# A change to a kernel

A Trainium2 kernel in raw Bass. Each change is traced through the code before it is run; then its result is given, and at the end why.

## The reference

~~~python
import numpy as np
import jax
import jax.numpy as jnp
def _softmax(x, axis=-1):
    return jax.nn.softmax(x, axis=axis)
def _gelu(x):
    return jax.nn.gelu(x, approximate=True)
def _silu(x):
    return jax.nn.silu(x)
def _sigmoid(x):
    return jax.nn.sigmoid(x)
def _layernorm(x, axis=-1, eps=1e-5):
    m = jnp.mean(x, axis=axis, keepdims=True)
    v = jnp.var(x, axis=axis, keepdims=True)
    return (x - m) / jnp.sqrt(v + eps)
def _scatter_add(tgt, idx, src, axis=0):
    return tgt.at[idx].add(src)
def _segment_sum(src, seg, n):
    return jax.ops.segment_sum(src, seg, n)
kernel_name = 'mk_adj_resnorm_d1_adj_512_8ec49c'
def setup_inputs(seed: int = 0):
    np.random.seed(seed)
    _w = jnp.asarray
    def _rec_inputs():
        import jax
        import jax.numpy as jnp
        _gk = jax.random.key(seed)
        x = -0.0002928 + 1 * jax.random.normal(jax.random.fold_in(_gk, 1), (8, 2048, 512), jnp.float32)
        _a = jax.random.bernoulli(jax.random.fold_in(_gk, 2), 0.00390625, (8, 2048, 2048))
        adj = _a.astype(jnp.int32)
        return x, adj
    x, adj = _rec_inputs()
    def _L0_gnn_setup():
        import jax, jax.numpy as jnp
        import numpy as np
        ALPHA = 0.2
        def _leaky(x):
            return jnp.where(x >= 0, x, ALPHA * x)
        key = jax.random.key(seed)
        k1, k2, k3, k4 = jax.random.split(key, 4)
        B, N, F_in, F_out = (4, 2048, 512, 512)
        h = jax.random.normal(k1, (B, N, F_in), dtype=jnp.float32)
        W = jax.random.normal(k2, (F_in, F_out), dtype=jnp.float32) * 0.05
        a = jax.random.normal(k3, (2 * F_out, 1), dtype=jnp.float32) * 0.05
        adj = jax.random.randint(k4, (B, N, N), 0, 2, dtype=jnp.int32)
        return {'h': h, 'W': W, 'a': a, 'adj': adj}
    _L0_gnn_all = _L0_gnn_setup()
    _L0_gnn_in = {k: v for k, v in _L0_gnn_all.items() if k in ('W', 'a', )}
    del _L0_gnn_all
    return {
        "x": x,
        "adj": adj,
        "L0_gnn_W": _L0_gnn_in["W"],
        "L0_gnn_a": _L0_gnn_in["a"],
    }
def reference(x, adj, L0_gnn_W, L0_gnn_a):
    import jax
    import jax.numpy as jnp
    def _L0_gnn_ref(h, W, a, adj):
        import jax, jax.numpy as jnp
        import numpy as np
        ALPHA = 0.2
        def _leaky(x):
            return jnp.where(x >= 0, x, ALPHA * x)
        F_out = W.shape[1]
        Wh = jnp.matmul(h, W)
        Wh_sg = jax.lax.stop_gradient(Wh)
        a1 = a[:F_out, 0]
        a2 = a[F_out:, 0]
        s_i = Wh_sg @ a1
        s_j = Wh_sg @ a2
        e = _leaky(s_i[:, :, None] + s_j[:, None, :])
        e = jnp.where(adj > 0, e, jnp.float32(-9000000000000000.0))
        attention = jax.nn.softmax(e, axis=1)
        h_prime = jnp.einsum('bij,bjf->bif', attention, Wh)
        return _leaky(h_prime)
    x = _layernorm(x + _L0_gnn_ref(x, L0_gnn_W, L0_gnn_a, adj), axis=-1)
    return x
_drawn_inputs = setup_inputs
def setup_inputs(seed=0):
    import zlib
    import numpy as np
    out = dict(_drawn_inputs(seed))
    spreads = {}
    factors = {}
    for name, (base, spread) in spreads.items():
        noise = np.random.default_rng([zlib.crc32(name.encode()), seed]).standard_normal(out[name].shape)
        drawn = base * np.exp(spread * noise) if base else spread * noise
        out[name] = jnp.asarray(drawn.astype(out[name].dtype))
    for name, factor in factors.items():
        out[name] = (out[name] * factor).astype(out[name].dtype)
    return out
~~~

## The kernel

This version passes the check below. Parts that the changes do not touch are left out, as marked.

~~~python
import concourse.bass as bass
from concourse import mybir
from contextlib import ExitStack
def graph_attention_resnorm(nc, x, adj, w, a, out):
    f32, f16, bf16, i32 = mybir.dt.float32, mybir.dt.float16, mybir.dt.bfloat16, mybir.dt.int32
    ALU, ACT, AX = mybir.AluOpType, mybir.ActivationFunctionType, mybir.AxisListType
    P = 128
    B, N, D = x.shape
    KT = D // P
    STEPS = N // P
    GT = 4
    GROUPS = STEPS // GT
    IT = STEPS // GT
    PAIR = 2
# ... lines 15 to 22 stand in the diff
    MASKED = -float(2 ** 53)
    SHIFT = 10.0
    TOP = float(2 ** 14)
    TINY = 1e-30
    CAST, TURN, RECT, SCORE, SPLIT = 8, 6, 6, 5, 4
    x_rows = x.rearrange("b (t p) d -> b t p d", p=P)
    out_rows = out.rearrange("b (t p) d -> b p t d", p=P)
    adj_rows = adj.rearrange("b (t p) j -> b p t j", p=P)
    w_rows = w.rearrange("(t p) f -> p t f", p=P)
    a_rows = a.rearrange("(s f) o -> s (f o)", s=2)
    ctx = ExitStack()
    with ctx:
        def sb(name, shape, dt=f32):
            return ctx.enter_context(nc.sbuf_tensor(name, shape, dt))
        def pb(name, shape, dt=f32):
            return ctx.enter_context(nc.psum_tensor(name, shape, dt))
        def sem(name):
            return ctx.enter_context(nc.semaphore(name))
        adj_sb = sb("adj_sb", [P, RING, CR, PAIR * P], i32)
        mask = sb("mask", [P, 2, STEPS, PAIR * P], bf16)
        score = sb("score", [P, 2, N])
        prob_hi = sb("prob_hi", [P, 2 * GT, N], f16)
        prob_lo = sb("prob_lo", [P, 2 * GT, N], f16)
        val_hi = sb("val_hi", [P, 2 * GT, D], f16)
# ... lines 47 to 55 stand in the diff
        w_lo = sb("w_lo", [P, KT, D], f16)
        wa = sb("wa", [P, 2, D])
        si = sb("si", [P, N])
        si_next = sb("si_next", [P, N])
        diag = sb("diag", [P, GT, P])
        ident = sb("ident", [P, P])
        ident_b = sb("ident_b", [P, P], bf16)
        ones = sb("ones", [P, P])
        junk_d = sb("junk_d", [P, 2, D], bf16)
        junk_a = sb("junk_a", [P, 2, D], bf16)
        s1 = sb("s1", [P, STEPS])
        s2_next = sb("s2_next", [P, STEPS])
# ... lines 68 to 74 stand in the diff
        negm = sb("negm", [P, 2])
# ... lines 76 to 86 stand in the diff
        turned = pb("turned", [P, N], bf16)
        proj = pb("proj", [P, D])
        aux = pb("aux", [P, D])
        main = [pb(f"main{k}", [P, D]) for k in range(IT)]
# ... lines 91 to 99 stand in the diff
        setup_act = sem("setup_act")
        setup_pe = sem("setup_pe")
        cast_done = sem("cast_done")
        turn_done = sem("turn_done")
        score_done = sem("score_done")
        rect_done = sem("rect_done")
        leaky_done = sem("leaky_done")
        negm_done = sem("negm_done")
        exp_done = sem("exp_done")
# ... lines 109 to 113 left out
        xlo_done = sem("xlo_done")
# ... lines 115 to 120 left out
        hrect_done = sem("hrect_done")
        hscaled_done = sem("hscaled_done")
        hleaky_done = sem("hleaky_done")
        resid_done = sem("resid_done")
        bn_part = sem("bn_part")
        bn_done = sem("bn_done")
        rstd_part = sem("rstd_part")
        rstd_done = sem("rstd_done")
        norm_done = sem("norm_done")
        sums_vec = sem("sums_vec")
        sums_act = sem("sums_act")
        diag_done = sem("diag_done")
        spread_done = sem("spread_done")
        spread_read = sem("spread_read")
        scale_part = sem("scale_part")
        scale_done = sem("scale_done")
        switched = sem("switched")
# ... lines 138 to 140 left out
        LEAD = {s.name: 1 for s in (hleaky_done, main_done, bn_done, hscaled_done, rstd_part, norm_done, resid_done)}
        LEAD.update({s.name: 16 for s in stored})
        def lead(eng, *sems):
            for s in sems:
                eng.sem_inc(s, LEAD[s.name])
        def wait(eng, s, b, per_batch, count):
            v = b * per_batch + count + (LEAD.get(s.name, 0) if per_batch else 0)
            if not isinstance(v, int) or v > 0:
                eng.wait_ge(s, v)
        def part(eng):
            eng.sem_inc(passed, 1)
# ... lines 152 to 182 stand in the diff
                        k = CS * pt + c
                        r, ck = pt // PAIR, CS * (pt % PAIR) + c
                        wait(sp, cast_done, pb_, CS * STEPS, k - RING + 1)
                        part(sp)
                        sp.dma_start(
                            adj_sb[:, k % RING, :, :],
                            adj_rows[pb_, :, CR * ck:CR * ck + CR, r * PAIR * P:(r + 1) * PAIR * P],
                        ).then_inc(adj_in[k % RING], 16)
                if real(b, l, TURN):
                    pb_, pt = place(b, l + TURN)
# ... lines 193 to 219 stand in the diff
            nc.gpsimd.memset(ident[:, :], 0.0).then_inc(const_made, 1)
            nc.gpsimd.memset(ones[:, :], 1.0).then_inc(const_made, 1)
            nc.gpsimd.memset(half[:, :], -0.5).then_inc(const_made, 1)
            pool.wait_ge(const_made, 3)
            nc.gpsimd.affine_select(out=ident[:, :], in_=ident[:, :], compare_op=ALU.not_equal, fill=1.0,
                                    base=0, pattern=[[-1, P]], channel_multiplier=1).then_inc(const_made, 1)
# ... lines 226 to 256 stand in the diff
            lead(act, hscaled_done)
            act.wait_ge(setup_vec, 7)
            nc.scalar.activation(w_scaled, w_sb, ACT.Copy, scale=wscale).then_inc(setup_act, 1)
            act.wait_ge(setup_act, 1)
            nc.scalar.activation(w_hi[:, :, :], w_scaled, ACT.Copy).then_inc(setup_act, 1)
            for s in range(2):
# ... lines 263 to 271 stand in the diff
                    last = nc.scalar.activation(diag[:, t, :], ident[:, :], ACT.Copy, scale=s1[:, GT * k + t:GT * k + t + 1])
                last.then_inc(diag_done, 1)
            def take_spread(b, k):
# ... lines 275 to 281 stand in the diff
                wait(act, plo_done, pb_, STEPS, pt - 1)
                wait(act, switched, pb_, 1, 1)
                nc.scalar.activation(score[:, pt % 2, :], si[:, :], ACT.Relu, bias=s2[:, pt:pt + 1],
                                     scale=RISE).then_inc(rect_done, 1)
            def exponential(b, l):
                pb_, pt = place(b, l + SCORE)
                q = pt % 2
                wait(act, score_done, pb_, STEPS, pt + 1)
                nc.scalar.activation(negm[:, q:q + 1], peak[:, q:q + 1], ACT.Copy, scale=-1.0, bias=SHIFT).then_inc(negm_done, 1)
                wait(act, negm_done, pb_, STEPS, pt + 1)
                wait(act, inv_done, pb_, STEPS, pt - 1)
                nc.scalar.activation(score[:, q, :], score[:, q, :], ACT.Exp, bias=negm[:, q:q + 1],
                                     accum_out=colsum[:, q:q + 1]).then_inc(exp_done, 1)
            def split_prob(b, l):
                pb_, pt = place(b, l + SPLIT)
                wait(act, exp_done, pb_, STEPS, pt + 1)
                wait(act, main_done, pb_, IT * STEPS, IT * GT * (pt // GT - 1))
                nc.scalar.activation(prob_hi[:, pt % (2 * GT), :], score[:, pt % 2, :], ACT.Copy).then_inc(phi_done, 1)
            def split_value(b, l):
                pb_, pt = place(b, l + SPLIT)
                wait(act, inv_done, pb_, STEPS, pt + 1)
                wait(act, proj_done, pb_, STEPS, pt + 1)
                nc.scalar.activation(val_hi[:, pt % (2 * GT), :], proj[:, :], ACT.Copy,
                                     scale=inv[:, pt % 2:pt % 2 + 1]).then_inc(vhi_done, 1)
            def split_x(b, l):
# ... lines 307 to 359 stand in the diff
                diagonals(0, k)
                take_spread(0, k)
            diagonal_of_max(0)
            run(act, step)
        @block.tensor
        def _(pe):
            def spread(n):
                return nc.tensor.matmul(aux[:, 0:n], ones[:, :], diag[:, 0:n // P, :], start=True, stop=True)
            lead(pe, main_done)
# ... lines 369 to 377 left out
            def spread_sums(b, k):
                wait(pe, diag_done, b, GROUPS + 1, k + 1)
                spread(P if k == GROUPS else GT * P).then_inc(spread_done, 1)
            def turn_mask(b, l):
                pb_, pt = place(b, l + TURN)
# ... lines 383 to 388 left out
            def turn_x(b, l):
                pb_, pt = place(b, l + SCORE)
                wait(pe, x_in[pt % 2], pb_, 16 * STEPS // 2, 16 * (pt // 2 + 1))
                wait(pe, xlo_done, pb_, STEPS, pt)
                for k in range(KT):
                    last = nc.tensor.transpose(aux[:, k * P:(k + 1) * P], x_sb[:, pt % 2, k * P:(k + 1) * P], ident[:, :])
                last.then_inc(xt_done, 1)
            def project(b, l):
                pb_, pt = place(b, l + SPLIT)
                wait(pe, xlo_done, pb_, STEPS, pt + 1)
                wait(pe, vlo_done, pb_, STEPS, pt)
                terms = [(xt_hi, w_hi), (xt_hi, w_lo), (xt_lo, w_hi)]
                for k in range(KT):
                    for n, (l_, r_) in enumerate(terms):
                        last = nc.tensor.matmul(proj[:, :], l_[:, pt % 2, k * P:(k + 1) * P], r_[:, k, :],
                                                start=(k == 0 and n == 0), stop=(k == KT - 1 and n == 2))
                last.then_inc(proj_done, 1)
# ... lines 406 to 412 stand in the diff
                    wait(pe, freed_act, b, STEPS, IT * l + k - IT + 1)
                else:
                    wait(pe, freed_vec, b, (GROUPS - 1) * STEPS, IT + IT * l + k - IT + 1 - STEPS)
                for j in range(GT):
                    if it == 0:
                        wait(pe, plo_done, b, STEPS, GT * g + j + 1)
                        wait(pe, vlo_done, b, STEPS, GT * g + j + 1)
                    ph = prob_hi[:, first + j, it * P:(it + 1) * P]
                    pl = prob_lo[:, first + j, it * P:(it + 1) * P]
                    nc.tensor.matmul(main[k][:, :], ph, val_hi[:, first + j, :], start=(j == 0), stop=False)
                    nc.tensor.matmul(main[k][:, :], ph, val_lo[:, first + j, :], start=False, stop=False)
# ... lines 424 to 452 stand in the diff
            run(pe, step)
        @block.vector
        def _(dve):
            dve.sem_inc(freed_vec, IT)
            lead(dve, bn_done, norm_done)
            dve.wait_ge(start_in, 32)
            nc.vector.tensor_reduce(wmax, w_sb, AX.XY, ALU.max, apply_absolute_value=True).then_inc(setup_vec, 1)
            dve.wait_ge(const_made, 5)
            dve.wait_ge(setup_vec, 1)
            nc.vector.tensor_scalar(diag[:, 0, :], ident[:, :], wmax, None, ALU.mult).then_inc(setup_vec, 1)
            dve.wait_ge(setup_pe, 1)
            nc.vector.reduce_max(wtop, aux[:, 0:P], AX.X).then_inc(setup_vec, 1)
            dve.wait_ge(setup_vec, 3)
            nc.vector.tensor_scalar(wtop, wtop, TINY, None, ALU.max).then_inc(setup_vec, 1)
            dve.wait_ge(setup_vec, 4)
            nc.vector.tensor_scalar(wunit, wtop, 1.0 / TOP ** 2, None, ALU.mult).then_inc(setup_vec, 1)
            nc.vector.reciprocal(winv, wtop).then_inc(setup_vec, 1)
            dve.wait_ge(setup_vec, 6)
            nc.vector.tensor_scalar(wscale, winv, TOP, None, ALU.mult).then_inc(setup_vec, 1)
            for s in range(2):
                for k in range(KT):
                    wait(dve, wa_part, 0, 0, s * KT + k - 1)
                    nc.vector.tensor_tensor_reduce(
                        out=junk_d[:, k % 2, :], in0=w_sb[:, k, :], in1=a_sb[:, s, :], scale=1.0, scalar=0.0,
                        op0=ALU.mult, op1=ALU.add, accum_out=wacol[:, s * KT + k:s * KT + k + 1]).then_inc(wa_part, 1)
            dve.wait_ge(wa_part, 2 * KT)
            for s in range(2):
                if s:
                    dve.wait_ge(setup_pe, 2)
                for k in range(KT):
                    last = nc.vector.tensor_scalar(diag[:, k, :], ident[:, :], wacol[:, s * KT + k:s * KT + k + 1],
                                                   None, ALU.mult)
                last.then_inc(setup_vec, 1)
            dve.wait_ge(setup_act, 2)
            nc.vector.tensor_tensor(w_lo[:, :, :], w_scaled, w_hi[:, :, :], ALU.subtract).then_inc(setup_vec, 1)
# ... lines 488 to 528 stand in the diff
                wait(dve, turn_done, pb_, STEPS, pt + 1)
                wait(dve, leaky_done, pb_, STEPS, pt + 1)
                part(dve)
                nc.vector.tensor_tensor_reduce(
                    out=score[:, q, :], in0=turned[:, :], in1=score[:, q, :], scale=ALPHA, scalar=-3.0e38,
                    op0=ALU.add, op1=ALU.max, accum_out=peak[:, q:q + 1]).then_inc(score_done, 1)
            def low_prob(b, l):
                pb_, pt = place(b, l + SPLIT)
                wait(dve, phi_done, pb_, STEPS, pt + 1)
# ... lines 538 to 544 stand in the diff
            def low_value(b, l):
                pb_, pt = place(b, l + SPLIT)
                wait(dve, vhi_done, pb_, STEPS, pt + 1)
                nc.vector.scalar_tensor_tensor(
                    out=val_lo[:, pt % (2 * GT), :], in0=proj[:, :], scalar=inv[:, pt % 2:pt % 2 + 1],
                    in1=val_hi[:, pt % (2 * GT), :], op0=ALU.mult, op1=ALU.subtract).then_inc(vlo_done, 1)
            def cast_mask(b, l, c):
                if real(b, l, CAST):
                    pb_, pt = place(b, l + CAST)
                    r, k, ck = pt // PAIR, CS * pt + c, CS * (pt % PAIR) + c
                    wait(dve, turn_done, pb_, STEPS, PAIR * (r - 1))
                    wait(dve, adj_in[k % RING], pb_, 16 * CS * STEPS // RING, 16 * (k // RING + 1))
                    nc.vector.tensor_scalar(mask[:, r % 2, CR * ck:CR * ck + CR, :], adj_sb[:, k % RING, :, :],
                                            0.0, MASKED, ALU.is_le, ALU.mult).then_inc(cast_done, 1)
            def low_x(b, l):
                pb_, pt = place(b, l + SCORE)
                wait(dve, xhi_done, pb_, STEPS, pt + 1)
                nc.vector.scalar_tensor_tensor(
                    out=xt_lo[:, pt % 2, :], in0=aux[:, :], scalar=xscale, in1=xt_hi[:, pt % 2, :],
                    op0=ALU.mult, op1=ALU.subtract).then_inc(xlo_done, 1)
            def add_rows(b, l, k):
                g, t = l // GT, l % GT
                it = IT * t + k
                wait(dve, main_done, b, IT * STEPS, IT * l + k + 1)
                if g == 1:
                    wait(dve, freed_act, b, STEPS, it + 1)
# ... lines 571 to 633 stand in the diff
            scales(0)
            run(dve, step)
_INS = ["x", "adj", "L0_gnn_W", "L0_gnn_a"]
def kernel(**inputs):
    import numpy as np
    import concourse.bacc as bacc
    from concourse.bass_utils import run_bass_kernel_spmd
    nc = bacc.Bacc("TRN2", target_bir_lowering=False, num_devices=1,
                   dynamic_dma_scratch_size=1024)
# ... lines 643 to 652 left out
~~~

## The check

Each version is built for the chip and then run in the instruction-level simulator with its race detector on. The run must end, and the outputs must be finite and agree with the reference within bounds. A version can fail by a data race, a semaphore race, a deadlock, NaN or inf, wrong values, a read of memory that it has not written, or a refusal by the build. The simulator fills memory that was never written with NaN and refuses most reads of bytes that still belong to an earlier tile.

## Change 1, to the kernel above

~~~diff
--- before.py
+++ after.py
@@ -15,8 +15,12 @@
     CHUNKS = 4
     CR = STEPS // CHUNKS
     CS = CHUNKS // PAIR
-    XS = 2
     RING = 4
+    SUMS = {4: (0, 1, 2), 5: (3, 4, 5), 6: (6, 7, 8), 7: (9, 10, 11), 8: (12, 13), 9: (14, 15)}
+    SPREADS = {5: 0, 6: 1, 7: 2, 9: 3, 10: 4}
+    ENDS = [(0, 1), (2, 3, 4), (5, 6, 7), (8, 9, 10), (11, 12, 13), (14, 15)]
+    END0 = STEPS - GT
+    FIRST, LAST = 4, STEPS + 4
     ALPHA = 0.2
     EPS = 1e-5
     RISE = 1 / ALPHA - 1
@@ -47,9 +51,8 @@
         val_lo = sb("val_lo", [P, 2 * GT, D], f16)
         acc = sb("acc", [P, STEPS, D])
         x_sb = sb("x_sb", [P, 2, D])
-        xstat = sb("xstat", [P, 2, D])
-        xres = sb("xres", [P, 2, D])
-        hrect = sb("hrect", [P, 2, D])
+        x_ring = sb("x_ring", [P, RING, D])
+        hrect = sb("hrect", [P, RING, D])
         xt_hi = sb("xt_hi", [P, 2, KT * P], f16)
         xt_lo = sb("xt_lo", [P, 2, KT * P], f16)
         w_hi = sb("w_hi", [P, KT, D], f16)
@@ -68,7 +71,7 @@
         s2 = sb("s2", [P, STEPS])
         l1 = sb("l1", [P, STEPS])
         small = sb("small", [P, 16])
-        l1max, xmax, xinv, xscale_next, unscale_next = (small[:, c:c + 1] for c in range(5))
+        l1max, xmax, xinv = (small[:, c:c + 1] for c in range(3))
         xscale, unscale_cur, unscale_neg, unscale_pos = (small[:, c:c + 1] for c in range(5, 9))
         wmax, wtop, winv, wscale, wunit = (small[:, c:c + 1] for c in range(9, 14))
         peak = sb("peak", [P, 2])
@@ -76,11 +79,12 @@
         colsum = sb("colsum", [P, 2])
         inv = sb("inv", [P, 2])
         wacol = sb("wacol", [P, 2 * KT])
-        bn = sb("bn", [P, IT, 6])
-        mv = sb("mv", [P, IT, 2])
-        vareps = sb("vareps", [P, IT])
-        rstd = sb("rstd", [P, IT])
-        half = sb("half", [P, IT])
+        EM = max(len(e) for e in ENDS)
+        bn = sb("bn", [P, EM, 6])
+        mv = sb("mv", [P, EM, 2])
+        vareps = sb("vareps", [P, EM])
+        rstd = sb("rstd", [P, EM])
+        half = sb("half", [P, EM])
         w_sb = acc[:, 0:KT, :]
         w_scaled = acc[:, KT:2 * KT, :]
         a_sb = acc[:, 2 * KT:2 * KT + 2, :]
@@ -91,9 +95,9 @@
         start_in = sem("start_in")
         adj_in = [sem(f"adj_in{k}") for k in range(RING)]
         x_in = [sem(f"x_in{k}") for k in range(2)]
-        xstat_in = [sem(f"xstat_in{k}") for k in range(2)]
-        xres_in = [sem(f"xres_in{k}") for k in range(2)]
-        stored = [sem(f"stored{k}") for k in range(GT)]
+        xstat_in = [sem(f"xstat_in{k}") for k in range(RING)]
+        xres_in = [sem(f"xres_in{k}") for k in range(RING)]
+        stored = [sem(f"stored{k}") for k in range(len(ENDS))]
         const_made = sem("const_made")
         setup_vec = sem("setup_vec")
         wa_part = sem("wa_part")
@@ -152,31 +156,48 @@
         def real(b, l, ahead):
             return not isinstance(b, int) or 0 <= STEPS * b + l + ahead < STEPS * B
         def run(eng, step):
-            for l in range(STEPS - CAST - 1, STEPS):
+            for l in range(STEPS - CAST - 1, LAST):
                 step(-1, l)
             with eng.Fori(0, B - 1) as b:
-                for l in range(STEPS):
+                for l in range(FIRST, LAST):
                     step(b, l)
-            for l in range(STEPS):
+            for l in range(FIRST, LAST):
                 step(B - 1, l)
         def place(b, l):
             return b + l // STEPS, l % STEPS
+        def follows(b):
+            return not isinstance(b, int) or 0 <= b < B - 1
+        def ends(b, l, after):
+            e = l - END0 - after
+            return e if 0 <= e < len(ENDS) and not (isinstance(b, int) and b < 0) else None
         @block.sync
         def _(sp):
             lead(sp, *stored)
             sp.dma_start(w_sb, w_rows).then_inc(start_in, 16)
             sp.dma_start(a_sb, a_rows.rearrange("s (o f) -> o s f", o=1).to_broadcast([P, 2, D])).then_inc(start_in, 16)
             def load_stat(b, t):
-                wait(sp, sums_vec, b, 2 * STEPS, 2 * (t - 1))
-                part(sp)
-                wait(sp, sums_act, b, STEPS, t - 1)
-                part(sp)
-                sp.dma_start(xstat[:, t % 2, :], x_rows[b, t, :, :]).then_inc(xstat_in[t % 2], 16)
+                if t < RING:
+                    if not isinstance(b, int) or b > 0:
+                        wait(sp, resid_done, b - 1, STEPS, 0)
+                        part(sp)
+                else:
+                    wait(sp, sums_vec, b, 2 * STEPS, 2 * (t - RING + 1))
+                    part(sp)
+                    wait(sp, sums_act, b, STEPS, t - RING + 1)
+                    part(sp)
+                sp.dma_start(x_ring[:, t % RING, :], x_rows[b, t, :, :]).then_inc(xstat_in[t % RING], 16)
+            def load_resid(b, t):
+                if t < RING:
+                    if follows(b):
+                        wait(sp, sums_vec, b + 1, 2 * STEPS, 2 * (STEPS - RING + t + 1))
+                        part(sp)
+                        wait(sp, sums_act, b + 1, STEPS, STEPS - RING + t + 1)
+                        part(sp)
+                else:
+                    wait(sp, resid_done, b, STEPS, t - RING + 1)
+                    part(sp)
+                sp.dma_start(x_ring[:, t % RING, :], x_rows[b, t, :, :]).then_inc(xres_in[t % RING], 16)
             def step(b, l):
-                if b != B - 1 if isinstance(b, int) else True:
-                    if not isinstance(b, int) and l < STEPS // XS or (isinstance(b, int) and b >= 0 and l < STEPS // XS):
-                        for t in range(XS * l, XS * l + XS):
-                            load_stat(b + 1, t)
                 if real(b, l, CAST + 1):
                     pb_, pt = place(b, l + CAST + 1)
                     for c in range(CS):
@@ -193,27 +214,26 @@
                     wait(sp, xt_done, pb_, STEPS, pt - 1)
                     part(sp)
                     sp.dma_start(x_sb[:, pt % 2, :], x_rows[pb_, pt, :, :]).then_inc(x_in[pt % 2], 16)
-                if isinstance(b, int) and b < 0:
-                    return
-                if l >= STEPS - GT:
-                    t = l - (STEPS - GT)
-                    for it in range(IT * t, IT * t + IT):
-                        wait(sp, resid_done, b, STEPS, max(it - 1, 0))
-                        part(sp)
-                        sp.dma_start(xres[:, it % 2, :], x_rows[b, it, :, :]).then_inc(xres_in[it % 2], 16)
-                    if t:
-                        store(b, t - 1)
-                    if t == GT - 1:
-                        store(b, t)
-            def store(b, t):
-                wait(sp, norm_done, b, STEPS, IT * t + IT)
+                if follows(b):
+                    for t in (SUMS[FIRST] if l == FIRST else ()) + SUMS.get(l + 1, ()):
+                        load_stat(b + 1, t)
+                e = ends(b, l, 0)
+                if e is not None:
+                    for t in ENDS[e]:
+                        load_resid(b, t)
+                e = ends(b, l, 2)
+                if e is not None:
+                    store(b, e)
+            def store(b, e):
+                t, n = ENDS[e][0], len(ENDS[e])
+                wait(sp, norm_done, b, STEPS, t + n)
                 part(sp)
-                sp.dma_start(out_rows[b, :, IT * t:IT * t + IT, :], acc[:, IT * t:IT * t + IT, :]).then_inc(stored[t], 16)
+                sp.dma_start(out_rows[b, :, t:t + n, :], acc[:, t:t + n, :]).then_inc(stored[e], 16)
             for t in range(STEPS):
                 load_stat(0, t)
             run(sp, step)
-            for t in range(GT):
-                sp.wait_ge(stored[t], 16 * B + LEAD[stored[t].name])
+            for e in range(len(ENDS)):
+                sp.wait_ge(stored[e], 16 * B + LEAD[stored[e].name])
         @block.gpsimd
         def _(pool):
             lead(pool, hleaky_done, rstd_part, resid_done)
@@ -226,31 +246,26 @@
             pool.wait_ge(const_made, 4)
             nc.gpsimd.tensor_copy(ident_b[:, :], ident[:, :]).then_inc(const_made, 1)
             def step(b, l):
+                e = ends(b, l, 1)
+                if e is not None:
+                    for t in ENDS[e]:
+                        wait(pool, hscaled_done, b, STEPS, t + 1)
+                        nc.gpsimd.tensor_tensor(acc[:, t, :], acc[:, t, :], hrect[:, t % RING, :], ALU.add).then_inc(hleaky_done, 1)
+                        wait(pool, hleaky_done, b, STEPS, t + 1)
+                        wait(pool, xres_in[t % RING], b, 16 * STEPS // RING, 16 * (t // RING + 1))
+                        nc.gpsimd.tensor_tensor(acc[:, t, :], acc[:, t, :], x_ring[:, t % RING, :], ALU.add).then_inc(resid_done, 1)
                 if real(b, l, RECT):
                     pb_, pt = place(b, l + RECT)
                     wait(pool, rect_done, pb_, STEPS, pt + 1)
                     nc.gpsimd.tensor_tensor(score[:, pt % 2, :], score[:, pt % 2, :], si[:, :], ALU.add).then_inc(leaky_done, 1)
-                if isinstance(b, int) and b < 0:
-                    return
-                if l >= STEPS - GT:
-                    t = l - (STEPS - GT)
-                    if t:
-                        deviations(b, t - 1)
-                    for it in range(IT * t, IT * t + IT):
-                        wait(pool, hscaled_done, b, STEPS, it + 1)
-                        nc.gpsimd.tensor_tensor(acc[:, it, :], acc[:, it, :], hrect[:, it % 2, :], ALU.add).then_inc(hleaky_done, 1)
-                        wait(pool, hleaky_done, b, STEPS, it + 1)
-                        wait(pool, xres_in[it % 2], b, 16 * STEPS // 2, 16 * (it // 2 + 1))
-                        nc.gpsimd.tensor_tensor(acc[:, it, :], acc[:, it, :], xres[:, it % 2, :], ALU.add).then_inc(resid_done, 1)
-                    if t == GT - 1:
-                        deviations(b, t)
-            def deviations(b, t):
-                wait(pool, bn_done, b, GT, t + 1)
-                part(pool)
-                nc.gpsimd.tensor_scalar(vareps[:, :], mv[:, :, 1], EPS, None, ALU.add).then_inc(rstd_part, 1)
-                wait(pool, rstd_part, b, GT, t + 1)
-                wait(pool, norm_done, b, STEPS, IT * t)
-                nc.gpsimd.tensor_tensor(rstd[:, :], vareps[:, :], half[:, :], ALU.pow).then_inc(rstd_done, 1)
+                if e is not None:
+                    n = len(ENDS[e])
+                    wait(pool, bn_done, b, len(ENDS), e + 1)
+                    part(pool)
+                    nc.gpsimd.tensor_scalar(vareps[:, 0:n], mv[:, 0:n, 1], EPS, None, ALU.add).then_inc(rstd_part, 1)
+                    wait(pool, rstd_part, b, len(ENDS), e + 1)
+                    wait(pool, norm_done, b, STEPS, ENDS[e][0])
+                    nc.gpsimd.tensor_tensor(rstd[:, 0:n], vareps[:, 0:n], half[:, 0:n], ALU.pow).then_inc(rstd_done, 1)
             run(pool, step)
         @block.scalar
         def _(act):
@@ -263,9 +278,9 @@
                 act.wait_ge(setup_pe, 2 + s)
                 nc.scalar.activation(wa[:, s, :], aux[:, :], ACT.Copy).then_inc(setup_act, 1)
             def sum_tile(b, t):
-                wait(act, xstat_in[t % 2], b, 16 * STEPS // 2, 16 * (t // 2 + 1))
+                wait(act, xstat_in[t % RING], b, 16 * STEPS // RING, 16 * (t // RING + 1))
                 wait(act, sums_act, b, STEPS, t - 1)
-                nc.scalar.activation(junk_a[:, t % 2, :], xstat[:, t % 2, :], ACT.Abs, accum_out=l1[:, t:t + 1]).then_inc(sums_act, 1)
+                nc.scalar.activation(junk_a[:, t % 2, :], x_ring[:, t % RING, :], ACT.Abs, accum_out=l1[:, t:t + 1]).then_inc(sums_act, 1)
             def diagonals(b, k):
                 wait(act, sums_vec, b, 2 * STEPS, 2 * (GT * k + GT))
                 for t in range(GT):
@@ -275,7 +290,7 @@
                 wait(act, spread_done, b, GROUPS + 1, k + 1)
                 nc.scalar.activation(si_next[:, GT * P * k:GT * P * (k + 1)], aux[:, :], ACT.Copy).then_inc(spread_read, 1)
             def diagonal_of_max(b):
-                wait(act, scale_part, b, 4, 1)
+                wait(act, scale_part, b, 3, 1)
                 nc.scalar.activation(diag[:, 0, :], ident[:, :], ACT.Copy, scale=l1max).then_inc(diag_done, 1)
             def rectify(b, l):
                 pb_, pt = place(b, l + RECT)
@@ -307,53 +322,55 @@
                 pb_, pt = place(b, l + SCORE)
                 wait(act, xt_done, pb_, STEPS, pt + 1)
                 wait(act, proj_done, pb_, STEPS, pt - 1)
+                if pt == 0:
+                    wait(act, scale_done, pb_, 1, 1)
                 nc.scalar.activation(xt_hi[:, pt % 2, :], aux[:, :], ACT.Copy, scale=xscale).then_inc(xhi_done, 1)
             def keep_first(b, it):
                 wait(act, main_done, b, IT * STEPS, it + 1)
-                wait(act, stored[it // IT], b, 16, 0)
+                wait(act, stored[next(e for e, ts in enumerate(ENDS) if it in ts)], b, 16, 0)
                 nc.scalar.activation(acc[:, it, :], main[it % IT][:, :], ACT.Copy).then_inc(freed_act, 1)
             def scale_rows(b, it):
                 wait(act, freed_vec, b, (GROUPS - 1) * STEPS, IT + (GROUPS - 2) * STEPS + it + 1)
-                wait(act, hleaky_done, b, STEPS, max(it - 1, 0))
-                if it == 0:
+                if it < RING:
+                    wait(act, hleaky_done, b, STEPS, 0)
                     wait(act, unscale_done, b, 1, 1)
-                nc.scalar.activation(hrect[:, it % 2, :], acc[:, it, :], ACT.Relu, scale=unscale_pos).then_inc(hrect_done, 1)
+                else:
+                    wait(act, hleaky_done, b, STEPS, it - RING + 1)
+                nc.scalar.activation(hrect[:, it % RING, :], acc[:, it, :], ACT.Relu, scale=unscale_pos).then_inc(hrect_done, 1)
                 wait(act, hrect_done, b, STEPS, it + 1)
                 nc.scalar.activation(acc[:, it, :], acc[:, it, :], ACT.Copy, scale=unscale_neg).then_inc(hscaled_done, 1)
             def step(b, l):
-                before = isinstance(b, int) and b < 0
-                follows = not isinstance(b, int) or 0 <= b < B - 1
-                g, t = l // GT, l % GT
-                def rows(k):
-                    if before:
-                        return
-                    if g == 0:
-                        keep_first(b, IT * t + k)
-                    if g == GROUPS - 1:
-                        scale_rows(b, IT * t + k)
+                def rows(l, k):
+                    mb, ml = place(b, l)
+                    if real(b, l, 0) and ml < GT:
+                        keep_first(mb, IT * ml + k)
                 if real(b, l, SPLIT):
                     split_prob(b, l)
-                rows(0)
+                rows(l - 1, IT - 1)
+                if follows(b) and l - 1 in SPREADS and SPREADS[l - 1] < GROUPS:
+                    take_spread(b + 1, SPREADS[l - 1])
+                if real(b, l, SCORE):
+                    exponential(b, l)
                 if real(b, l, SPLIT):
                     split_value(b, l)
-                if real(b, l, SCORE):
-                    exponential(b, l)
-                rows(1)
-                if follows and l < STEPS // XS:
-                    for q in range(XS * l, XS * l + XS):
-                        sum_tile(b + 1, q)
-                if follows and l % 2 == 0 and 2 <= l <= 2 * GROUPS:
-                    take_spread(b + 1, l // 2 - 1)
+                if real(b, l, RECT):
+                    rectify(b, l)
+                rows(l, 0)
                 if real(b, l, SCORE):
                     split_x(b, l)
-                if real(b, l, RECT):
-                    rectify(b, l)
-                rows(2)
-                if follows and l % 2 == 1 and l < 2 * GROUPS:
-                    diagonals(b + 1, l // 2)
-                if follows and l == 2 * GROUPS:
-                    diagonal_of_max(b + 1)
-                rows(3)
+                if follows(b):
+                    for t in SUMS.get(l, ()):
+                        sum_tile(b + 1, t)
+                    if SPREADS.get(l, GROUPS) < GROUPS:
+                        diagonals(b + 1, SPREADS[l])
+                    if SPREADS.get(l) == GROUPS:
+                        diagonal_of_max(b + 1)
+                rows(l, 1)
+                e = ends(b, l, 0)
+                if e is not None:
+                    for t in ENDS[e]:
+                        scale_rows(b, t)
+                rows(l, 2)
             for t in range(STEPS):
                 sum_tile(0, t)
             for k in range(GROUPS):
@@ -406,7 +423,7 @@
             def rows(b, l, k):
                 g, t = l // GT, l % GT
                 it = IT * t + k
-                first = 2 * GT * 0 + GT * (g % 2)
+                first = GT * (g % 2)
                 if g == 0 and t == 0:
                     wait(pe, freed_vec, b, (GROUPS - 1) * STEPS, k + 1)
                 elif g == 0 or (g == 1 and t == 0):
@@ -424,29 +441,25 @@
                     last = nc.tensor.matmul(main[k][:, :], pl, val_hi[:, first + j, :], start=False, stop=(j == GT - 1))
                 last.then_inc(main_done, 1)
             def step(b, l):
-                before = isinstance(b, int) and b < 0
-                follows = not isinstance(b, int) or 0 <= b < B - 1
+                makes = real(b, l, 0)
+                mb, ml = place(b, l)
                 if real(b, l, SPLIT):
                     project(b, l)
-                if follows and l % 2 == 0 and 2 <= l <= 2 * GROUPS:
-                    spread_sums(b + 1, l // 2 - 1)
-                if not before:
-                    rows(b, l, 0)
-                if follows and l == 2 * GROUPS + 1:
-                    spread_sums(b + 1, GROUPS)
+                if real(b, l, SCORE):
+                    if follows(b) and l - 1 in SPREADS:
+                        wait(pe, spread_read, b + 1, GROUPS + 1, SPREADS[l - 1] + 1)
+                    turn_x(b, l)
+                if makes:
+                    rows(mb, ml, 0)
                 if real(b, l, TURN):
                     turn_mask(b, l)
-                if not before:
-                    rows(b, l, 1)
-                if follows and l % 2 == 0 and 2 <= l <= 2 * GROUPS:
-                    wait(pe, spread_read, b + 1, GROUPS + 1, l // 2)
-                if follows and l == 2 * GROUPS + 1:
-                    wait(pe, spread_read, b + 1, GROUPS + 1, GROUPS + 1)
-                if real(b, l, SCORE):
-                    turn_x(b, l)
-                if not before:
-                    rows(b, l, 2)
-                    rows(b, l, 3)
+                for k in range(1, IT):
+                    if makes:
+                        rows(mb, ml, k)
+                if follows(b) and l in SPREADS:
+                    pb_, pt = place(b, l + SCORE)
+                    wait(pe, xlo_done, pb_, STEPS, pt + 1)
+                    spread_sums(b + 1, SPREADS[l])
             for k in range(GROUPS + 1):
                 spread_sums(0, k)
                 wait(pe, spread_read, 0, GROUPS + 1, k + 1)
@@ -488,41 +501,37 @@
             dve.wait_ge(setup_vec, 10)
             dve.wait_ge(setup_act, 4)
             def sum_tile(b, t):
-                wait(dve, xstat_in[t % 2], b, 16 * STEPS // 2, 16 * (t // 2 + 1))
+                wait(dve, xstat_in[t % RING], b, 16 * STEPS // RING, 16 * (t // RING + 1))
                 for side, sums in enumerate((s1, s2_next)):
                     wait(dve, sums_vec, b, 2 * STEPS, 2 * t + side - 1 if t else 0)
                     nc.vector.tensor_tensor_reduce(
-                        out=junk_d[:, side, :], in0=xstat[:, t % 2, :], in1=wa[:, side, :], scale=1.0, scalar=0.0,
+                        out=junk_d[:, side, :], in0=x_ring[:, t % RING, :], in1=wa[:, side, :], scale=1.0, scalar=0.0,
                         op0=ALU.mult, op1=ALU.add, accum_out=sums[:, t:t + 1]).then_inc(sums_vec, 1)
             def largest_sum(b):
                 wait(dve, sums_act, b, STEPS, STEPS)
                 nc.vector.reduce_max(l1max, l1[:, :], AX.X).then_inc(scale_part, 1)
-            def scales(b):
-                wait(dve, spread_done, b, GROUPS + 1, GROUPS + 1)
-                nc.vector.reduce_max(xmax, aux[:, 0:P], AX.X).then_inc(spread_read, 1)
-                wait(dve, spread_read, b, GROUPS + 1, GROUPS + 1)
-                nc.vector.tensor_scalar(xmax, xmax, TINY, None, ALU.max).then_inc(scale_part, 1)
-                wait(dve, scale_part, b, 4, 2)
-                nc.vector.reciprocal(xinv, xmax).then_inc(scale_part, 1)
-                nc.vector.tensor_scalar(unscale_next, xmax, wunit, None, ALU.mult).then_inc(scale_part, 1)
-                wait(dve, scale_part, b, 4, 4)
-                nc.vector.tensor_scalar(xscale_next, xinv, TOP, None, ALU.mult).then_inc(scale_done, 1)
             def take_unscale(b):
                 wait(dve, hscaled_done, b, STEPS, 0)
                 nc.vector.tensor_scalar(unscale_neg, unscale_cur, ALPHA, None, ALU.mult)
                 nc.vector.tensor_scalar(unscale_pos, unscale_cur, 1 - ALPHA, None, ALU.mult).then_inc(unscale_done, 1)
-            def switch(b):
-                wait(dve, leaky_done, b, STEPS, 0)
+            def scales(b):
+                wait(dve, spread_done, b, GROUPS + 1, GROUPS + 1)
                 wait(dve, xhi_done, b, STEPS, 0)
                 wait(dve, xlo_done, b, STEPS, 0)
                 wait(dve, unscale_done, b, 1, 0)
-                wait(dve, scale_done, b, 1, 1)
+                nc.vector.reduce_max(xmax, aux[:, 0:P], AX.X).then_inc(spread_read, 1)
                 wait(dve, spread_read, b, GROUPS + 1, GROUPS + 1)
+                nc.vector.tensor_scalar(xmax, xmax, TINY, None, ALU.max).then_inc(scale_part, 1)
+                wait(dve, scale_part, b, 3, 2)
+                nc.vector.reciprocal(xinv, xmax).then_inc(scale_part, 1)
+                nc.vector.tensor_scalar(unscale_cur, xmax, wunit, None, ALU.mult)
+                wait(dve, scale_part, b, 3, 3)
+                nc.vector.tensor_scalar(xscale, xinv, TOP, None, ALU.mult).then_inc(scale_done, 1)
+            def switch(b):
+                wait(dve, leaky_done, b, STEPS, 0)
+                wait(dve, spread_read, b, GROUPS + 1, GROUPS)
                 nc.vector.tensor_copy(si[:, :], si_next[:, :])
-                nc.vector.tensor_scalar(s2[:, :], s2_next[:, :], RISE, None, ALU.mult)
-                nc.vector.tensor_copy(unscale_cur, unscale_next)
-                nc.vector.tensor_copy(xscale, xscale_next).then_inc(switched, 1)
-                wait(dve, switched, b, 1, 1)
+                nc.vector.tensor_scalar(s2[:, :], s2_next[:, :], RISE, None, ALU.mult).then_inc(switched, 1)
             def mask_score(b, l):
                 pb_, pt = place(b, l + SCORE)
                 q = pt % 2
@@ -538,7 +547,7 @@
                 nc.vector.tensor_tensor(prob_lo[:, pt % (2 * GT), :], score[:, pt % 2, :], prob_hi[:, pt % (2 * GT), :],
                                         ALU.subtract).then_inc(plo_done, 1)
             def invert(b, l):
-                pb_, pt = place(b, l + SPLIT)
+                pb_, pt = place(b, l + SCORE)
                 wait(dve, exp_done, pb_, STEPS, pt + 1)
                 wait(dve, vlo_done, pb_, STEPS, pt - 1)
                 nc.vector.reciprocal(inv[:, pt % 2:pt % 2 + 1], colsum[:, pt % 2:pt % 2 + 1]).then_inc(inv_done, 1)
@@ -571,63 +580,59 @@
                 else:
                     wait(dve, freed_vec, b, (GROUPS - 1) * STEPS, IT + (g - 2) * STEPS + it + 1)
                 nc.vector.tensor_tensor(acc[:, it, :], main[k][:, :], acc[:, it, :], ALU.add).then_inc(freed_vec, 1)
-            def moments(b, t):
-                for k in range(IT):
-                    wait(dve, resid_done, b, STEPS, IT * t + k + 1)
-                    wait(dve, bn_done, b, GT, t)
-                    nc.vector.bn_stats(bn[:, k, :], acc[:, IT * t + k, :]).then_inc(bn_part, 1)
-                wait(dve, bn_part, b, STEPS, IT * t + IT)
-                wait(dve, rstd_part, b, GT, t)
+            def moments(b, e):
+                for k, t in enumerate(ENDS[e]):
+                    wait(dve, resid_done, b, STEPS, t + 1)
+                    wait(dve, bn_done, b, len(ENDS), e)
+                    nc.vector.bn_stats(bn[:, k, :], acc[:, t, :]).then_inc(bn_part, 1)
+                wait(dve, bn_part, b, STEPS, ENDS[e][-1] + 1)
+                wait(dve, rstd_part, b, len(ENDS), e)
+                wait(dve, norm_done, b, STEPS, ENDS[e][0])
                 part(dve)
-                for k in range(IT):
+                for k in range(len(ENDS[e])):
                     last = nc.vector.bn_aggr(mv[:, k, :], bn[:, k, :])
                 last.then_inc(bn_done, 1)
-            def normalise(b, t):
-                wait(dve, rstd_done, b, GT, t + 1)
-                for k in range(IT):
-                    it = IT * t + k
-                    nc.vector.tensor_scalar(acc[:, it, :], acc[:, it, :], mv[:, k, 0:1], rstd[:, k:k + 1],
+            def normalise(b, e):
+                wait(dve, rstd_done, b, len(ENDS), e + 1)
+                for k, t in enumerate(ENDS[e]):
+                    nc.vector.tensor_scalar(acc[:, t, :], acc[:, t, :], mv[:, k, 0:1], rstd[:, k:k + 1],
                                             ALU.subtract, ALU.mult).then_inc(norm_done, 1)
             def step(b, l):
-                before = isinstance(b, int) and b < 0
-                follows = not isinstance(b, int) or 0 <= b < B - 1
-                g, t = l // GT, l % GT
-                def rows(k):
-                    if not before and g > 0:
-                        add_rows(b, l, k)
+                def rows(l, k):
+                    mb, ml = place(b, l)
+                    if real(b, l, 0) and ml >= GT:
+                        add_rows(mb, ml, k)
                 if real(b, l, SCORE):
                     mask_score(b, l)
-                rows(0)
+                rows(l - 1, IT - 1)
+                e = ends(b, l, 2)
+                if e is not None:
+                    normalise(b, e)
+                if l == STEPS - RECT and real(b, l, RECT):
+                    switch(b + 1)
+                if l == STEPS - SCORE and not (isinstance(b, int) and b < 0):
+                    take_unscale(b)
+                if l == STEPS - SCORE and follows(b):
+                    scales(b + 1)
                 if real(b, l, SPLIT):
-                    invert(b, l)
                     low_prob(b, l)
                     low_value(b, l)
+                rows(l, 0)
                 cast_mask(b, l, 0)
-                rows(1)
-                if follows and l < STEPS // XS:
-                    for q in range(XS * l, XS * l + XS):
-                        sum_tile(b + 1, q)
-                    if l == STEPS // XS - 1:
-                        largest_sum(b + 1)
-                if follows and l == 2 * GROUPS + 1:
-                    scales(b + 1)
                 if real(b, l, SCORE):
                     low_x(b, l)
-                if l == STEPS - RECT and not before:
-                    take_unscale(b)
-                if l == STEPS - RECT and real(b, l, RECT):
-                    switch(b + 1)
-                rows(2)
-                last_group = not before and g == GROUPS - 1
-                if last_group and t:
-                    moments(b, t - 1)
-                rows(3)
+                    invert(b, l)
+                rows(l, 1)
+                if follows(b):
+                    for t in SUMS.get(l, ()):
+                        sum_tile(b + 1, t)
+                    if l == max(SUMS):
+                        largest_sum(b + 1)
                 cast_mask(b, l, 1)
-                if last_group and t:
-                    normalise(b, t - 1)
-                if last_group and t == GT - 1:
-                    moments(b, t)
-                    normalise(b, t)
+                rows(l, 2)
+                e = ends(b, l, 1)
+                if e is not None:
+                    moments(b, e)
             for t in range(STEPS):
                 sum_tile(0, t)
             largest_sum(0)
~~~

### Trace

1. The diff in order:
   - Constants: `XS` goes; `SUMS`, `SPREADS`, `ENDS`, `END0`=12, `FIRST`=4 and `LAST`=20 come.
   - `xstat` and `xres` merge into the 4-slot `x_ring`; `hrect` gets 4 slots; `bn`, `mv` and the rest get `EM`=3 entries.
   - `xscale_next` and `unscale_next` go. `xstat_in` and `xres_in` become 4 each, `stored` becomes 6.
   - `run` walks l=4..19. The sync loads and stores are reordered.
   - Pool handles residual and deviations by `ENDS`.
   - ACT, PE and DVE steps are reordered. `scales` writes `xscale` and `unscale_cur` directly, and `scale_part` counts 3 per batch. `invert` moves to `SCORE`.

2. Space, bytes per partition. `adj_sb`, `mask`, `score`: 49152. `prob_*`: 65536. `val_*`: 16384. `acc`: 32768. `x_sb`, `x_ring`, `hrect`: 20480. `xt_*`: 4096. `w_*`: 8192. `wa`: 4096. `si` pair: 16384. `diag`: 2048. `ident`, `ident_b`, `ones`: 1280. Junk: 4096. The small ones are about 520. The sum is near 225030. The Trainium skill's SBUF page gives 224 KiB = 229376 active; less the 1024 scratch that the builder call names, 228352 remain. It fits by about 3.3 KB.

3. Loop coverage. The prologue has b=-1, l=7..19, global step -9..3. The loop has l=4..19, and the last batch has l=4..19. Global steps are contiguous. Row helpers use `place` and `real(b, l, 0)`: (-1,16) gives (0,0), and (B-1,16) gives false. The trailing `rows(l - 1, IT - 1)` at (B-1,16) covers (15,3). At l=4 it gives (3,3), so `keep_first(b, 15)`. No row is lost or doubled.

4. Does a stat load overwrite a live `x_ring` slot? `load_stat(b+1, t<4)` waits `resid_done` >= 16b+1, which means every residual through batch b-1; batch b's residual loads come only at l=12. For t>=4 both sums of tile t-4 are awaited. Ordered.

5. Does a residual load overwrite a live slot? With `follows(b)` true, t=0 waits `sums_vec` for tile 12 of b+1 and `sums_act` likewise, the last user of slot 0. With b=B-1 no wait is printed, and the last user is residual 12..15 of B-2. Sync previously ran `store(B-2, 5)` at l=19, waiting for all 16 `norm_done`. DVE's `moments` waited `resid_done` for tile 15 before those. Closed by that chain.

6. DMA counts: each semaphore of `xstat_in` and `xres_in` gets four loads per batch, 64, matching `16 * STEPS // RING`. Every later load on a slot follows the consumer's wait, so no wait can be met by a partial later DMA.

7. Sums schedule: at sync l=4 tiles 0,1,2 then 3,4,5 are issued; tiles 4 and 5 wait for the sums of 0 and 1, done in DVE/ACT step 4. Sync 5 issues 6..8, needing sums through 4, done in step 5 from tiles loaded at sync 4. Sync 8 issues 14,15, needing 10,11 from step 7. Adj and x loads for the next step precede them. No cycle.

8. Spreads and `aux`: PE ends step 9 with `spread_sums(b+1, 3)`, after `xlo_done` of the tile at l+5. ACT reads it at step 10, and `turn_x` at step 10 waits `spread_read` for 4. At step 10 the fifth spread is written, ACT having put `l1max` in `diag` after `take_spread` 3 had waited `spread_done`. DVE reads it in `scales` at step 11, and `turn_x` at step 11 waits for 5. Bank use is serial.

9. Could `scales` change scales under a reader? It waits `xhi_done` and `xlo_done` for the whole previous batch, and `unscale_done` for `take_unscale(b)`, issued just before. `split_x` for pt 0 waits `scale_done`; its `xhi_done` carries that order to `low_x`. The uncounted `unscale_cur` write precedes the `scale_done` increment, and the later `take_unscale` is reached through `low_x`'s wait. The removed `switched` wait on DVE is replaced by that chain. In the prologue `scales(0)` runs before `switch(0)` at l=10.

10. `switch(b+1)` at step 10 waits `leaky_done` 16(b+1), from Pool step 9, and four spread reads; ACT makes the fourth before the `rectify` that waits `switched`. `s2_next` is complete because `diagonals` 3 waited 32 sums. No deadlock.

11. `invert` at l works on l+5 after `exp_done`, which ACT issues before `split_value`. ACT's `split_value` at l+1 needs it. `inv` slot reuse waits `vlo_done` of pt-2, and `colsum` reuse waits `inv_done` of pt-2. Both hold.

12. Epilogue. ACT step 12 scales rows 0,1, whose last additions are DVE (12,0),(12,1). Step 13 takes 2,3,4, needing (12,3) and (13,0), both in DVE 13. Step 17 takes 14,15; (15,3) falls in DVE 16. `hrect` tile 4 waits `hleaky_done` for tile 0, made first in Pool 13. ACT 14's tiles 5..7 wait for leaky 1..3 in Pool 14, which needs Pool 13 finished and so DVE 13's `moments(0)`; neither depends on ACT 14.

13. Statistics reuse: `moments(e)` overwrites `mv` only after `norm_done` for `ENDS[e][0]`, and normalise(e-1) sits earlier in the same DVE step. That wait also proves the old `vareps` was consumed. `bn_done`, `rstd_part` and `rstd_done` all use 6 per batch; the leads match. The operand `mv[:, 0:n, 1]` with n<=3 stays inside. All of it is SBUF, which Pool may touch.

14. The next batch's `keep_first` against stores: it 0..2 at l=16 wait `stored[0]`, `stored[1]` from sync 14 and 15. It 11 at l=19 waits `stored[4]` from sync 18. It 14 at l=19 waits `stored[5]`, issued at sync 19 after DVE 19's early `normalise(5)`, whose `rstd_done` comes from Pool 18. DVE reaches it after `mask_score` 19, which depends on PE and Pool of step 18. No cycle closes. The value (b+1)*16 plus lead 16 is the right one.

15. PE against the probability ring: `split_prob` at l=4 waits `main_done` 16, and PE (3,3) needs `freed_act` 12, from ACT step 3. PE (4,3) needs 16, from ACT step 4's trailing row. PE (16,3) needs DVE (15,3), early in DVE 16. All lead backwards.

16. The lines of `turn_mask` and some semaphore declarations are left out; cast runs two tiles ahead as before. The riskiest new access is the `x_ring` residual load of the last batch, closed by the wait of `store(B-2, 5)` on `norm_done`. The narrow space margin and the density of the chains leave some doubt; no failing step was found, so the forecast is that the version passes.

Verdict before the run: it passes the check (chance of passing: 82 in 100).

### Result

The version passed the check.

## Why change 1 passed

A near version deadlocked:

~~~text
DeadlockException: Deadlock detected!
simulate(): machine quiescent with 38 timeline(s) still parked — deadlock:
  core 0 I-1077: parked on SemWait { wait: SyncWait { sync_type: semaphore, id: 129, ant_name: Some("rect_done"), wait_mode: sem_ge_reg, wait_value: None, wait_reg: Some("Pool_tmp_1074") }, receive_overhead_ns: 35 }
  core 0 I-284: parked on SemWait { wait: SyncWait { sync_type: semaphore, id: 154, ant_name: Some("sums_vec"), wait_mode: sem_ge_reg, wait_value: None, wait_reg: Some("SP_tmp_281") }, receive_overhead_ns: 0 }
[cut]
~~~

From that version to this one:

~~~diff
--- before.py
+++ after.py
@@ -216,5 +216,5 @@
                     sp.dma_start(x_sb[:, pt % 2, :], x_rows[pb_, pt, :, :]).then_inc(x_in[pt % 2], 16)
                 if follows(b):
-                    for t in SUMS.get(l + 1, ()) + (SUMS[FIRST] if l == FIRST else ()):
+                    for t in (SUMS[FIRST] if l == FIRST else ()) + SUMS.get(l + 1, ()):
                         load_stat(b + 1, t)
                 e = ends(b, l, 0)
~~~

The load order in the sync step at `l == FIRST` is where this could most easily break. There both terms apply: `SUMS[FIRST]` is (0, 1, 2) and `SUMS.get(5)` is (3, 4, 5). In `load_stat`, a tile with `t >= RING` waits on `sums_vec` for `2 * (t - RING + 1)`. Tile 4 therefore needs 2 increments beyond the earlier batches, both of them tile 0's sums. This version issues tile 0 first, so `sum_tile(b + 1, 0)` on DVE and ACT can run and free the slot.

The near version put (3, 4, 5) first. Tile 3 passes, because it waits only on `resid_done`. Tile 4 then waits for sums of a tile whose `dma_start` stands later on the same queue. That is the message's `SP_tmp_281` parked on `sums_vec`. DVE and ACT would wait on `xstat_in[0]`. ACT, held in step 4, never reaches the next `rectify`, which is the likely reason Pool is parked on `rect_done`.

The rule comes from the code: a queue that waits before issuing the load its wait depends on cannot go on. Later steps are safe by count: at l=5, tile 8 needs the sums of tile 4, loaded at l=4. The ring's other reuse, by residual loads, waits on sums or `resid_done`; in the last batch it rests on the earlier store's wait for `norm_done`.

On a chip. No chip run of this version is shown, and a pass in the simulator leaves that open.

The trace in hindsight. The forecast was right. Step 7 decided it: it gives the issue order "tiles 0,1,2 then 3,4,5" and ties tiles 4 and 5 to the sums of 0 and 1, which is exactly the order the near version reversed.

Step 12 is false in "wait for leaky 1..3 in Pool 14": `ENDS[0]` is (0, 1), so tile 1's `hleaky_done` comes in Pool step 13, and only tiles 2 and 3 of those three come in step 14. The conclusion stands.

Step 2's space sum recounts to 225028 bytes, and the build accepted it. The pass settles the doubts about space and the wait chains for the build and the simulator. Step 16 rested in part on left-out lines for `turn_mask`.

To carry over. When a change moves ring-buffer loads into batches on one queue, check within each batch that no load waits for a consumer of a tile whose own load is issued later on that queue, especially in the first step, where two batches are joined.
